# A change to a kernel

A Trainium2 kernel in Tile for eight cores. Each change is traced through the code before it is run; then its result is given, and at the end why.

## The inputs

From the reference program:

~~~python
kernel_name = 'mk_adaln_ffn_d1_seqx_r2_156cc9'
~~~

The reference program's inputs, by name, type and shape, before any split over the cores:

~~~text
x: bfloat16 [8, 512, 1024]
cond_1: bfloat16 [8, 1]
L0_cond_Wq: bfloat16 [1024, 1024]
L0_cond_Wk: bfloat16 [1024, 1024]
L0_cond_Wv: bfloat16 [1024, 1024]
L0_cond_Wo: bfloat16 [1024, 1024]
L0_ffn_weight: bfloat16 [1024, 1024]
L0_ffn_bias: bfloat16 [1024]
~~~

## The kernel

This version passes the check below.

~~~python
import concourse.bass as bass
from concourse import dve_ops
from concourse import mybir
from concourse.libnrt import PhysicalAddress, get_dma_mask_from_physical
from concourse.masks import make_identity
from contextlib import ExitStack
BF = mybir.dt.bfloat16
F16 = mybir.dt.float16
F32 = mybir.dt.float32
I32 = mybir.dt.int32
ALU = mybir.AluOpType
ACTF = mybir.ActivationFunctionType
AX = mybir.AxisListType
ENG = mybir.EngineType
GROUPS = [list(range(8))]
CHIP = ("core_a", "core_b", "hbm")
MAGIC16 = 1536.0
OFF = [0, 512, 1024, 896]
PIECES = [
    (0, 0, 512), (0, 512, 512), (1, 0, 256), (1, 256, 256), (1, 512, 256), (1, 768, 256),
    (2, 0, 256), (2, 256, 256), (2, 512, 256), (2, 768, 256),
    (3, 0, 256), (3, 256, 256), (3, 512, 256), (3, 768, 256),
]
OWN = {
    0: [(0, 0, 512)], 1: [(0, 512, 1024)], 3: [(1, 0, 512)], 5: [(1, 512, 1024)], 6: [(2, 0, 512)], 8: [(2, 512, 1024)],
    10: [(3, 0, 512), (3, 512, 768)], 13: [(3, 768, 1024)],
}
R_LO, R_HI = 1e-10, 1e10
TILES = [0, 1, 3, 2]
LOCAL = 2
def input_shard_spec():
    return {
        "x": (CHIP, None, None),
        "cond_1": (CHIP, None),
        "L0_cond_Wk": (CHIP, None),
        "L0_cond_Wv": (CHIP, None),
        "L0_cond_Wo": (CHIP, None),
        "L0_ffn_weight": (CHIP, None),
    }
def kernel(tc, ins, outs):
    nc = tc.nc
    out = outs[0]
    x_d = ins["x"]
    wq_d = ins["L0_cond_Wq"]
    with ExitStack() as es:
        def sb(name, bufs=1, **kw):
            return es.enter_context(tc.tile_pool(name=name, bufs=bufs, **kw))
        cst = sb("const")
        big = sb("big")
        pp = sb("pp")
        wts = sb("wts", 5)
        mid = sb("mid", 3)
        psg = es.enter_context(tc.tile_pool(name="psg", bufs=2, space=bass.MemoryType.PSUM))
        es.enter_context(tc.manual_schedule(engines={ENG.PE, ENG.DVE, ENG.Activation, ENG.Pool}))
        esA = ExitStack()
        early = esA.enter_context(tc.tile_pool(name="early", bufs=1))
        psA = ExitStack()
        psa = psA.enter_context(tc.tile_pool(name="psa", bufs=6, space=bass.MemoryType.PSUM))
        def gtile(name, shape=(128, 512), dt=F32):
            return psg.tile(list(shape), dt, name=name, tag="g")
        x_sb = big.tile([128, 4, 1024], BF, name="x_sb")
        SRC = {1: "L0_cond_Wk", 2: "L0_cond_Wv", 3: "L0_cond_Wo", 4: "L0_ffn_weight"}
        nat = [early.tile([128, 1024], BF, name=f"nat{i}") for i in range(5)]
        wqn = [early.tile([128, 1024], BF, name=f"wqn{j}") for j in range(LOCAL)]
        def load_shard(i, eng):
            eng.dma_start(nat[i][:], ins[SRC[i]][:, :])
        nc.sync.dma_start(x_sb[:, 0, :], x_d[0, 0:128, :])
        nc.scalar.dma_start(x_sb[:, 1, :], x_d[0, 128:256, :])
        nc.sync.dma_start(x_sb[:, 2, :], x_d[0, 256:384, :])
        def load_pair(j, engs):
            for i in range(2):
                h = 4 * j + 2 * i
                engs[i].dma_start(wqn[j][64 * i:64 * i + 64, :], wq_d[64 * h:64 * h + 64, :])
        load_pair(0, (nc.scalar, nc.sync))
        load_shard(1, nc.sync)
        nc.sync.dma_start(x_sb[:, 3, :], x_d[0, 384:512, :])
        pid = nc.sync.partition_id()
        load_pair(1, (nc.sync, nc.sync))
        nc.sync.dma_start(nat[0][:], wq_d[bass.ds(pid * 128, 128), :])
        cond_bc = cst.tile([128, 1], BF, name="cond_bc")
        bias_bc = cst.tile([128, 1024], BF, name="bias_bc")
        warm = cst.tile([128, 512], BF, name="warm")
        nc.vector.memset(warm[:], 0.0)
        ident = cst.tile([128, 128], BF, name="ident")
        make_identity(nc, ident[:])
        ones = cst.tile([128, 128], F32, name="ones")
        nc.vector.memset(ones[:], 1.0)
        scale = cst.tile([128, 1], F32, name="scale")
        magic16 = cst.tile([128, 1], F32, name="magic16")
        nc.vector.memset(magic16[:], MAGIC16)
        unmagic16 = cst.tile([128, 512], F16, name="unmagic16")
        nc.gpsimd.memset(unmagic16[:], -MAGIC16)
        ident16 = cst.tile([128, 128], F16, name="ident16")
        nc.gpsimd.tensor_copy(ident16[:], ident[:])
        v_sb = big.tile([128, 4, 16, 65], BF, name="v_sb")
        nc.gpsimd.memset(v_sb[:, :, :, 64:65], 1.0)
        nc.gpsimd.dma_start(cond_bc[:], ins["cond_1"][:, :].broadcast_to([128, 1]))
        cmask = cst.tile([128, 512], BF, name="cmask")
        nc.gpsimd.memset(cmask[:], 0.0)
        nc.gpsimd.affine_select(
            out=cmask[:, 384:512], in_=cmask[:, 384:512], pattern=[[-1, 128]], compare_op=ALU.is_ge, fill=-3e38,
            base=0, channel_multiplier=1,
        )
        junk = cst.tile([128, 1], F32, name="junk")
        nc.scalar.activation(junk[:], ones[:, 0:1], ACTF.Exp)
        pwm = gtile("pwm")
        for i in range(6):
            nc.tensor.matmul(pwm[:], lhsT=warm[:, 0:128], rhs=warm[:], start=True, stop=True)
        x_t = mid.tile([128, 8, 512], BF, name="x_t", tag="m")
        w_all = [wts.tile([128, 8, 1024], BF, name=f"w_all{i}", tag="w") for i in range(5)]
        w_t = [early.tile([128, 1024], BF, name=f"w_t{i}") for i in range(5)]
        wq_l = [early.tile([128, 1024], BF, name=f"wq_l{j}") for j in range(LOCAL)]
        def transpose8(dst, src, eng, pt):
            for d in range(8):
                nc.tensor.transpose(pt[:, d * 128:(d + 1) * 128], src[:, d * 128:(d + 1) * 128], ident[:])
            eng(dst, pt[:].rearrange("p (d f) -> p d f", d=8))
        def trA(dst, src, eng):
            transpose8(dst, src, eng, psa.tile([128, 1024], BF, name="ptA", tag="a"))
        def trG(dst, src, eng):
            transpose8(dst, src, eng, gtile("pt", (128, 1024), BF))
        def dve(dst, src):
            nc.vector.tensor_copy(dst, src)
        def act(dst, src):
            nc.scalar.copy(dst, src)
        def v8(ap):
            return ap.rearrange("p (d f) -> p d f", d=8)
        q_t = mid.tile([128, 8, 512], BF, name="q_t", tag="m")
        k_t = mid.tile([128, 8, 512], BF, name="k_t", tag="m")
        def proj_t(dst, w, j):
            pq = gtile("pq")
            for d in range(8):
                nc.tensor.matmul(pq[:], lhsT=w(d), rhs=x_t[:, d, :], start=(d == 0), stop=(d == 7))
            nc.vector.tensor_copy(dst[:, j, :], pq[:])
        asum8 = cst.tile([1, 8], F32, name="asum8")
        alpha = cst.tile([128, 1], F32, name="alpha")
        asum = cst.tile([128, 1], F32, name="asum")
        asum1 = cst.tile([1, 1], F32, name="asum1")
        asum_tot = cst.tile([1, 1], F32, name="asum_tot")
        asum_lo = cst.tile([1, 2], F32, name="asum_lo")
        asum_bf = cst.tile([1, 3], BF, name="asum_bf")
        ones_bf = cst.tile([1, 128], BF, name="ones_bf")
        nc.gpsimd.memset(ones_bf[:], 1.0)
        asum_bc = cst.tile([128, 1], F32, name="asum_bc")
        half = cst.tile([128, 2], F32, name="half")
        p_t = pp.tile([128, 8, 2, 1280], BF, name="p_t", offset=0)
        def piece(i, g):
            return w_all[i][:].rearrange("p r f -> p (r f)")[:, 4096 * g:4096 * g + 4096].rearrange(
                "p (h r f) -> p h r f", h=2, r=8
            )
        def pair_w(i, j):
            w = piece(i, j // 4).rearrange("p h r (e d) -> p h (r e) d", d=4)
            c = 128 * (j % 4)
            return lambda d: w[:, d // 4, c:c + 128, d % 4]
        def K(j):
            proj_t(k_t, pair_w(1, j), j)
        def Q(j):
            proj_t(q_t, (lambda d: wq_l[j][:, d * 128:(d + 1) * 128]) if j < LOCAL else pair_w(0, j), j)
        pv = {}
        def v_mm(t, h, d0=0, d1=8, ps=None):
            if (t, h) not in pv:
                pv[t, h] = gtile("pv")[:] if ps is None else ps("pv")[:, 0, :]
            for d in range(d0, d1):
                nc.tensor.matmul(
                    pv[t, h], lhsT=x_t[:, d, t * 128:(t + 1) * 128],
                    rhs=w_all[2][:, 4 * h:4 * h + 4, d * 128:(d + 1) * 128], start=(d == 0), stop=(d == 7),
                )
            if d1 == 8:
                (act if t or h else dve)(v_sb[:, t, 8 * h:8 * h + 8, 0:64], pv.pop((t, h)).rearrange("p (h e) -> p h e", h=8))
        with tc.collective(
            replica_groups=GROUPS, shared_outs=[*[w[:] for w in w_all], asum8[:]], sems=8,
        ) as cc:
            recv = cc.sems
            def w_send(i):
                inc = cc.remote_dma_broadcast_einops(
                    w_all[i][:], w_t[i][:], remote_sem=recv[i], repeat="R p f -> S p R f"
                )
                cc.wait_inc(recv[i], inc, acquire=[w_all[i][:]])
            def piece_send(i, g):
                sem = recv[i + 6 * g]
                inc = cc.remote_dma_broadcast_einops(
                    piece(i, g), w_t[i][:, 512 * g:512 * g + 512].rearrange("p (h f) -> p h f", h=2),
                    remote_sem=sem, repeat="R p h f -> S p h R f",
                )
                cc.wait_inc(sem, inc, acquire=[piece(i, g)])
            def tr_pieces(i):
                dst = w_t[i][:].rearrange("p (g h e d) -> p g h d e", g=2, h=2, d=4)
                pt = psa.tile([128, 8, 2, 64], BF, name="ptP", tag="a")
                for d in range(8):
                    nc.tensor.transpose(
                        pt[:, d, :, :].rearrange("p g f -> p (g f)"), nat[i][:, d * 128:(d + 1) * 128], ident[:]
                    )
                src = pt[:].rearrange("p (h d) g e -> p g h d e", h=2)
                nc.scalar.copy(dst[:, 0, 0], src[:, 0, 0])
                nc.vector.tensor_copy(dst[:, 0, 1], src[:, 0, 1])
                return lambda: nc.vector.tensor_copy(dst[:, 1], src[:, 1])
            def tr_both(dst, src):
                for h, eng in enumerate((act, dve)):
                    pt = psa.tile([128, 512], BF, name="ptB", tag="a")
                    for d in range(4):
                        nc.tensor.transpose(
                            pt[:, d * 128:(d + 1) * 128], src[:, (4 * h + d) * 128:(4 * h + d + 1) * 128], ident[:]
                        )
                    eng(dst[:, 4 * h:4 * h + 4, :], pt[:].rearrange("p (d f) -> p d f", d=4))
            trA(x_t[:, :, 0:128], x_sb[:, 0, :], dve)
            for t in range(1, 3):
                tr_both(x_t[:, :, t * 128:(t + 1) * 128], x_sb[:, t, :])
            tr_both(v8(wq_l[0]), wqn[0])
            odd_k = tr_pieces(1)
            piece_send(1, 0)
            pq0 = gtile("pq0")
            def q0(c, ds):
                for d in ds:
                    nc.tensor.matmul(
                        pq0[:, c], lhsT=wq_l[0][:, d * 128:(d + 1) * 128], rhs=x_t[:, d, c],
                        start=(d == 0), stop=(d == 7),
                    )
            q0(slice(0, 384), range(5))
            tr_both(x_t[:, :, 384:512], x_sb[:, 3, :])
            q0(slice(0, 384), range(5, 8))
            tr_both(v8(wq_l[1]), wqn[1])
            q0(slice(384, 512), range(8))
            nc.vector.tensor_scalar(scale[:], cond_bc[:], 4.0, 0.125, ALU.min, ALU.mult)
            nc.vector.tensor_copy(q_t[:, 0, :], pq0[:])
            odd_q = tr_pieces(0)
            piece_send(0, 0)
            odd_k()
            piece_send(1, 1)
            odd_q()
            piece_send(0, 1)
            load_shard(2, nc.gpsimd)
            load_shard(4, nc.gpsimd)
            load_shard(3, nc.gpsimd)
            nc.gpsimd.dma_start(bias_bc[:], ins["L0_ffn_bias"][:].unsqueeze(0).broadcast_to([128, 1024]))
            Q(1)
            K(0)
            K(1)
            psA.close()
            psS = ExitStack()
            pss = psS.enter_context(
                tc.tile_pool(name="pss", bufs=3, space=bass.MemoryType.PSUM, reuse_waits="tile")
            )
            def stile(name):
                return pss.tile([128, 2, 512], F32, name=name, tag="s")
            def scores(j):
                for blocks in ((0,), (1, 3), (2,)):
                    s = stile("s")
                    c = 0
                    for kb in blocks:
                        n = 512 - 128 * kb
                        for i in range(2):
                            nc.tensor.matmul(
                                s[:, i, c:c + n],
                                lhsT=k_t[64 * i:64 * i + 64, j, kb * 128:(kb + 1) * 128],
                                rhs=q_t[64 * i:64 * i + 64, j, kb * 128:512],
                                start=True, stop=True,
                            )
                        c += n
                    o = OFF[blocks[0]]
                    nc.scalar.activation(p_t[:, j, :, o:o + c], s[:, :, 0:c], ACTF.Exp, scale=scale[:])
                    for kb in blocks:
                        o = OFF[kb]
                        nc.gpsimd.affine_select(
                            out=p_t[:, j, :, o:o + 128], in_=p_t[:, j, :, o:o + 128],
                            pattern=[[0, 2], [1, 128]], compare_op=ALU.is_ge, fill=0.0, base=0, channel_multiplier=-1,
                        )
            scores(0)
            Q(2)
            K(2)
            scores(1)
            todo = [(i, b) for i in (2, 3, 4) for b in range(16)]
            def dve_blocks(n):
                for _ in range(n):
                    i, b = todo.pop(0)
                    r, c = 32 * (b // 4), 32 * (b % 4)
                    nc.vector.transpose(v8(w_t[i])[c:c + 32, :, r:r + 32], v8(nat[i])[r:r + 32, :, c:c + 32])
            dve_blocks(6)
            for j in range(3, 8):
                if j == 5:
                    nc.vector.tensor_reduce(asum_tot[:], asum8[:], AX.X, ALU.add)
                    rest = asum_tot[:]
                    for i in range(3):
                        nc.vector.tensor_copy(asum_bf[:, i:i + 1], rest)
                        if i < 2:
                            nc.vector.tensor_tensor(asum_lo[:, i:i + 1], rest, asum_bf[:, i:i + 1], ALU.subtract)
                            rest = asum_lo[:, i:i + 1]
                Q(j)
                if j == 3:
                    nc.vector.tensor_reduce(asum[:], nat[4][:], AX.X, ALU.add, apply_absolute_value=True)
                if j == 4:
                    ps_a = pss.tile([128, 512], F32, name="ps_a", tag="s")
                    nc.tensor.matmul(ps_a[0:1, 0:1], lhsT=asum[:], rhs=ones[:, 0:1], start=True, stop=True)
                    nc.vector.tensor_copy(asum1[:], ps_a[0:1, 0:1])
                    inc = cc.remote_dma_broadcast_einops(
                        asum8[:], asum1[:], remote_sem=recv[5], repeat="R p f -> S p (R f)"
                    )
                    cc.wait_inc(recv[5], inc, acquire=[asum8[:]])
                if j == 6:
                    ps_b = pss.tile([128, 512], F32, name="ps_b", tag="s")
                    nc.tensor.matmul(ps_b[:, 0:3], lhsT=ones_bf[:], rhs=asum_bf[:], start=True, stop=True)
                    nc.vector.tensor_reduce(asum_bc[:], ps_b[:, 0:3], AX.X, ALU.add)
                    nc.vector.tensor_scalar(alpha[:], asum_bc[:], 1.0 / (1024.0 * 1024.0), 1e-5, ALU.mult, ALU.max)
                    nc.vector.tensor_scalar(half[:, 0:1], alpha[:], 0.5, None, ALU.mult)
                    nc.vector.tensor_scalar(half[:, 1:2], alpha[:], -0.5, None, ALU.mult)
                dve_blocks(3 if j == 3 else 4)
                if j == 4:
                    w_send(2)
                if j == 6:
                    w_send(3)
                if j == 7:
                    scores(6)
                K(j)
                dve_blocks({3: 3, 7: 8}.get(j, 4))
                if j < 7:
                    scores(j - 1)
            assert not todo
            v_mm(0, 0, 0, 4)
            scores(7)
            v_mm(0, 0, 4, 8)
            nc.vector.tensor_scalar(nat[4][:], w_t[4][:], half[:, 1:2], None, ALU.is_lt)
            nc.vector.scalar_tensor_tensor(
                w_t[4][:], w_t[4][:], half[:, 0:1], nat[4][:], ALU.is_gt, ALU.subtract
            )
            w_send(4)
            v_mm(0, 1)
        esA.close()
        late = sb("late", reuse_waits="tile")
        a_nat = [late.tile([128, 16, 64], BF, name=f"a_nat{t}") for t in range(4)]
        rl = cst.tile([128, 4, 16], F32, name="rl")
        def attend(t):
            for g in range(2):
                po = stile("po")
                pov = po[:, :, 0:260].rearrange("p b (h e) -> p b h e", h=4)
                for h8 in range(8):
                    h = 8 * g + h8
                    for kb in range(t + 1):
                        o = OFF[kb] + (t - kb) * 128
                        nc.tensor.matmul(
                            pov[:, h8 // 4, h8 % 4, :], lhsT=p_t[:, h // 4 + 4 * (h % 2), h % 4 // 2, o:o + 128], rhs=v_sb[:, kb, h, :],
                            start=(kb == 0), stop=(kb == t),
                        )
                gs = slice(8 * g, 8 * g + 8)
                nc.vector.reciprocal(rl[:, t, gs].rearrange("p (b h) -> p b h", b=2), pov[:, :, :, 64])
                nc.vector.tensor_tensor(
                    a_nat[t][:, gs, :].rearrange("p (b h) e -> p b h e", b=2), pov[:, :, :, 0:64],
                    rl[:, t, gs].rearrange("p (b h) -> p b h", b=2).unsqueeze(3).broadcast_to([128, 2, 4, 64]), ALU.mult,
                )
        for t in range(4):
            nc.gpsimd.tensor_tensor(x_sb[:, t, :], x_sb[:, t, :], bias_bc[:], ALU.add)
        a_t = late.tile([128, 8, 512], BF, name="a_t")
        todo = [(t, b) for t in TILES for b in range(16)]
        def a_cols(t):
            return TILES.index(t) * 128
        def a_blocks(n):
            for _ in range(n):
                t, b = todo.pop(0)
                r, c = 32 * (b // 4), 32 * (b % 4)
                nc.vector.transpose(
                    a_t[c:c + 32, :, a_cols(t) + r:a_cols(t) + r + 32],
                    v8(a_nat[t][:].rearrange("p h e -> p (h e)"))[r:r + 32, :, c:c + 32],
                )
        v_mm(1, 0, 0, 3)
        attend(0)
        v_mm(1, 0, 3, 8)
        a_blocks(14)
        v_mm(1, 1, ps=stile)
        v_mm(2, 0)
        attend(1)
        a_blocks(18)
        v_mm(2, 1)
        v_mm(3, 0)
        v_mm(3, 1)
        attend(3)
        attend(2)
        def a_transpose(t):
            transpose8(
                a_t[:, :, a_cols(t):a_cols(t) + 128], a_nat[t][:].rearrange("p h e -> p (h e)"), dve,
                gtile("pt", (128, 1024), BF),
            )
        good = cst.tile([128, 64], F32, name="good")
        cnt = cst.tile([128, 1], F32, name="cnt")
        lf = rl[:].rearrange("p t h -> p (t h)")
        nc.vector.tensor_scalar(good[:], lf, R_HI, None, ALU.is_lt)
        nc.vector.scalar_tensor_tensor(good[:], lf, R_LO, good[:], ALU.is_gt, ALU.mult, accum_out=cnt[:])
        flag = cst.tile([1, 1], I32, name="flag")
        psS.close()
        pw = [[None] * 2 for _ in range(4)]
        psw = es.enter_context(tc.tile_pool(name="psw", bufs=1, space=bass.MemoryType.PSUM, reuse_waits="tile"))
        def wo_mm(t, h, e0=0, e1=8):
            if pw[t][h] is None:
                pw[t][h] = psw.tile([128, 512], F32, name="pw", tag="w", bufs=4)
            for e in range(e0, e1):
                nc.tensor.matmul(
                    pw[t][h][:], lhsT=a_t[:, e, t * 128:(t + 1) * 128],
                    rhs=w_all[3][:, 4 * h:4 * h + 4, e * 128:(e + 1) * 128], start=(e == 0), stop=(e == 7),
                )
        a_blocks(1)
        wo_mm(0, 0)
        wo_mm(0, 1, 0, 1)
        ps_f = psw.tile([128, 256], F32, name="ps_f", tag="f", bufs=2)
        nc.tensor.matmul(ps_f[0:1, 0:1], lhsT=cnt[:], rhs=ones[:, 0:1], start=True, stop=True)
        nc.vector.tensor_scalar(flag[:], ps_f[0:1, 0:1], 8191.5, None, ALU.is_lt)
        qx = [None] * 4
        sc = [None] * 4
        mx = [None] * 4
        qx_t = [None] * 4
        def wo_max(t, h):
            if mx[t] is None:
                mx[t] = late.tile([128, 4], F32, name="mx", bufs=2)
                sc[t] = late.tile([128, 4], F32, name="sc", bufs=4)
            m, s = mx[t], sc[t]
            nc.vector.tensor_reduce(
                m[:, h:h + 1], pw[t][h][:], AX.X, ALU.max, apply_absolute_value=True
            )
            if h == 0:
                nc.vector.tensor_scalar(s[:, 0:1], m[:, 0:1], 1e-5, 1.0 / 127.0, ALU.max, ALU.mult)
            else:
                nc.vector.scalar_tensor_tensor(s[:, 0:1], m[:, h:h + 1], 1.0 / 127.0, s[:, 0:1], ALU.mult, ALU.max)
        a_blocks(2)
        wo_max(0, 0)
        wo_mm(0, 1, 1, 8)
        wo_mm(1, 0, 0, 2)
        a_blocks(2)
        unsafe = nc.values_load(flag[0:1, 0:1], min_val=0, max_val=1)
        with tc.If(unsafe != 0):
            with tc.For_i(0, 2, 1) as odd:
                with tc.For_i(0, 4, 1) as jj:
                    qs = late.tile([128, 512], BF, name="qs")
                    ks = late.tile([128, 512], BF, name="ks")
                    vs = late.tile([128, 4, 3, 65], BF, name="vs")
                    nc.vector.tensor_copy(qs[:].unsqueeze(1), q_t[:, bass.ds(odd * 4 + jj, 1), :])
                    nc.vector.tensor_copy(ks[:].unsqueeze(1), k_t[:, bass.ds(odd * 4 + jj, 1), :])
                    nc.vector.tensor_copy(vs[:], v_sb[:, :, bass.ds(jj * 4 + odd, 3), :])
                    for i in range(2):
                        hs = slice(64 * i, 64 * i + 64)
                        for t in range(4):
                            n = 128 * (t + 1)
                            ps = psw.tile([128, 512], F32, name="ps", tag="f", bufs=2)
                            nc.tensor.matmul(
                                ps[:, 0:n], lhsT=qs[hs, t * 128:n], rhs=ks[hs, 0:n], start=True, stop=True
                            )
                            s2 = late.tile([128, 512], F32, name="s2")
                            nc.vector.scalar_tensor_tensor(
                                s2[:, 0:n], ps[:, 0:n], scale[:], cmask[:, 512 - n:512], ALU.mult, ALU.add
                            )
                            nm = late.tile([128, 1], F32, name="nm")
                            nc.vector.tensor_reduce(nm[:], s2[:, 0:n], AX.X, ALU.max)
                            nc.vector.tensor_scalar(nm[:], nm[:], -1.0, None, ALU.mult)
                            pe = late.tile([128, 512], BF, name="pe")
                            nc.scalar.activation(pe[:, 0:n], s2[:, 0:n], ACTF.Exp, bias=nm[:])
                            pt = gtile("pte", (128, 512), BF)
                            for kb in range(t + 1):
                                ksl = slice(kb * 128, (kb + 1) * 128)
                                nc.tensor.transpose(pt[:, ksl], pe[:, ksl], ident[:])
                            pes = late.tile([128, 512], BF, name="pes")
                            nc.vector.tensor_copy(pes[:, 0:n], pt[:, 0:n])
                            po = psw.tile([128, 65], F32, name="pof", tag="f", bufs=2)
                            for kb in range(t + 1):
                                nc.tensor.matmul(
                                    po[:], lhsT=pes[:, kb * 128:(kb + 1) * 128], rhs=vs[:, kb, 2 * i, :],
                                    start=(kb == 0), stop=(kb == t),
                                )
                            rf = late.tile([128, 1], F32, name="rf")
                            nc.vector.reciprocal(rf[:], po[:, 64:65])
                            nc.vector.tensor_scalar(
                                a_nat[t][:, bass.ds(jj * 4 + odd + 2 * i, 1), :], po[:, 0:64].unsqueeze(1), rf[:], None, ALU.mult
                            )
            for t in range(4):
                a_transpose(t)
            wo_mm(0, 0)
            wo_max(0, 0)
            wo_mm(0, 1)
            wo_mm(1, 0, 0, 2)
        os_w = wts.tile([128, 8, 1024], BF, name="os_w", tag="w")
        rcv = [
            wts.tile([128, 8, 1024], BF, name="rcv0", tag="w"),
            wts.tile([128, 8, 1024], BF, name="rcv1", tag="w"),
            pp.tile([128, 8, 1024], BF, name="rcv2", offset=0),
            pp.tile([128, 8, 1024], BF, name="rcv3", offset=16384),
        ]
        def quant(t):
            s = sc[t]
            nc.vector.reciprocal(s[:, 1:2], s[:, 0:1])
            qx[t] = [late.tile([128, 512], F16, name=f"qx{i}", bufs=2) for i in range(2)]
            for h in range(2):
                nc.scalar.activation(qx[t][h][:], pw[t][h][:], ACTF.Identity, scale=s[:, 1:2], bias=magic16[:])
        def saturate(dst, src):
            nc.vector.custom_op(
                dve_ops.TENSOR_ADD_SAT, out=dst.rearrange("p e f -> p (e f)"), in0=src.rearrange("p e f -> p (e f)"),
                in1=unmagic16[:, 0:128 * src.shape[1]], s0=127.0, s1=-128.0,
            )
        def tq(t, h):
            if h == 0:
                qx_t[t] = [late.tile([128, 4, 128], BF, name=f"qx_t{i}", bufs=2) for i in range(2)]
            pt = gtile("ptq", (128, 4, 128), F16)
            for e in range(4):
                nc.tensor.transpose(pt[:, e, :], qx[t][h][:, e * 128:(e + 1) * 128], ident16[:])
            saturate(qx_t[t][h][:], pt[:])
            if h == 1:
                nc.vector.tensor_tensor(sc[t][:, 2:3], sc[t][:, 0:1], alpha[:], ALU.mult)
        pf = {}
        def ffn_mm(t, c, n, es=range(8), first=True, last=True):
            if (t, c) not in pf:
                pf[t, c] = psw.tile([128, n], F32, name="pf", tag="f", bufs=2)
            for i, e in enumerate(es):
                nc.tensor.matmul(
                    pf[t, c][:], lhsT=lhs_q(t, e), rhs=w_all[4][:, c // 128:(c + n) // 128, e * 128:(e + 1) * 128],
                    start=first and i == 0, stop=last and i == len(es) - 1,
                )
        def lhs_q(t, e):
            per = 8 // len(qx_t[t])
            return qx_t[t][e // per][:, e % per, :]
        def ffn_out(t, c, n):
            nc.vector.scalar_tensor_tensor(
                os_w[:, t, c:c + n], pf[t, c][:], sc[t][:, 2:3], x_sb[:, TILES[t], c:c + n], ALU.mult, ALU.add,
            )
        def ffn(t, c, n):
            ffn_mm(t, c, n)
            ffn_out(t, c, n)
        def ffn_split(t, c, n, halves=(0, 1)):
            cuts = {2: (0, 4, 6, 8), 1: (0, 6, 8)}[len(halves)]
            for i, (lo, hi) in enumerate(zip(cuts, cuts[1:])):
                ffn_mm(t, c, n, range(lo, hi), first=lo == 0, last=hi == 8)
                if i < len(halves):
                    tq(t + 1, halves[i])
            ffn_out(t, c, n)
        wo_max(0, 1)
        quant(0)
        wo_mm(1, 0, 2, 8)
        a_blocks(3)
        wo_max(1, 0)
        wo_mm(1, 1, 0, 5)
        tq(0, 0)
        wo_mm(1, 1, 5, 8)
        tq(0, 1)
        a_blocks(1)
        wo_max(1, 1)
        quant(1)
        a_blocks(5)
        ffn(0, 0, 512)
        a_blocks(2)
        ffn(0, 512, 512)
        wo_mm(2, 0, 0, 5)
        a_blocks(2)
        tq(1, 0)
        wo_mm(2, 0, 5, 8)
        tq(1, 1)
        wo_max(2, 0)
        wo_mm(2, 1)
        a_blocks(4)
        wo_max(2, 1)
        quant(2)
        pf[1, 0] = psw.tile([128, 256], F32, name="pf", tag="w", bufs=4)
        a_blocks(1)
        ffn(1, 0, 256)
        a_blocks(2)
        ffn(1, 256, 256)
        a_blocks(2)
        ffn_split(1, 512, 256, (0,))
        pf[1, 768] = psw.tile([128, 256], F32, name="pf", tag="w", bufs=4)
        a_blocks(2)
        ffn_split(1, 768, 256, (1,))
        a_blocks(2)
        ffn(2, 0, 256)
        a_blocks(1)
        ffn(2, 256, 256)
        assert not todo
        wo_mm(3, 0)
        wo_max(3, 0)
        pw[3] = [pw[3][0]]
        for q in range(2):
            p = psw.tile([128, 256], F32, name="pwq", tag="w", bufs=4)
            pw[3].append(p)
            for e in range(8):
                nc.tensor.matmul(
                    p[:], lhsT=a_t[:, e, 384:512], rhs=w_all[3][:, 4 + 2 * q:6 + 2 * q, e * 128:(e + 1) * 128],
                    start=(e == 0), stop=(e == 7),
                )
            wo_max(3, 1 + q)
        s3 = sc[3]
        nc.vector.reciprocal(s3[:, 1:2], s3[:, 0:1])
        o3 = [pw[3][0][:, 0:256], pw[3][0][:, 256:512], pw[3][1][:], pw[3][2][:]]
        q3 = [late.tile([128, 256], F16, name=f"q3{i}") for i in range(4)]
        qx_t[3] = [late.tile([128, 2, 128], BF, name=f"q3t{i}") for i in range(4)]
        pt3 = [None] * 4
        def act_round(i):
            nc.scalar.activation(q3[i][:], o3[i], ACTF.Identity, scale=s3[:, 1:2], bias=magic16[:])
        def dve_round(i):
            nc.vector.tensor_scalar(q3[i][:], o3[i], s3[:, 1:2], MAGIC16, ALU.mult, ALU.add)
        def t_chunk(i):
            pt3[i] = gtile("ptq3", (128, 2, 128), F16)
            for e in range(2):
                nc.tensor.transpose(pt3[i][:, e, :], q3[i][:, e * 128:(e + 1) * 128], ident16[:])
        def e_chunk(i):
            saturate(qx_t[3][i][:], pt3[i][:])
        act_round(0)
        act_round(1)
        act_round(3)
        dve_round(2)
        ffn(2, 512, 256)
        ffn_mm(2, 768, 256, range(4), last=False)
        t_chunk(2)
        e_chunk(2)
        ffn_mm(2, 768, 256, range(4, 6), first=False, last=False)
        t_chunk(0)
        e_chunk(0)
        ffn_mm(2, 768, 256, range(6, 8), first=False)
        ffn_mm(3, 0, 256, (4, 5), last=False)
        t_chunk(1)
        ffn_out(2, 768, 256)
        e_chunk(1)
        ffn_mm(3, 0, 256, (0, 1), first=False, last=False)
        t_chunk(3)
        e_chunk(3)
        nc.vector.tensor_tensor(s3[:, 2:3], s3[:, 0:1], alpha[:], ALU.mult)
        pf[3, 256] = psw.tile([128, 256], F32, name="pf", tag="w", bufs=4)
        ffn_mm(3, 256, 256, (4, 5, 0, 1), last=False)
        ffn_mm(3, 0, 256, (2, 3, 6, 7), first=False)
        ffn_out(3, 0, 256)
        ffn_mm(3, 256, 256, (2, 3, 6, 7), first=False)
        ffn_out(3, 256, 256)
        ffn(3, 512, 256)
        ffn(3, 768, 256)
        def rows(t):
            return slice(TILES[t] * 128, TILES[t] * 128 + 128)
        with tc.collective(replica_groups=GROUPS, shared_outs=[r[:] for r in rcv], sems=len(PIECES)) as cc:
            for arm in tc.SwitchCoreId([ENG.Pool, ENG.SP], n=128):
                rank = arm.logical % 8
                chip = [PhysicalAddress.from_phys(arm.pa.phys - arm.pa.pnc + c, node_id=arm.node_id_4) for c in range(8)]
                root = next(p for p in chip if p.to_logical() == arm.logical - rank)
                if rank == 0:
                    cc.wait_entry_barrier(synchronizes=[r[:] for r in rcv])
                    total = sum(
                        get_dma_mask_from_physical(p.phys, root.phys).bit_count() for p in chip if p.phys != root.phys
                    )
                    for i, (t, c, n) in enumerate(PIECES):
                        for to, lo, hi in OWN.get(i, ()):
                            nc.sync.dma_start(out[0, rows(to), lo:hi], os_w[:, to, lo:hi])
                        cc.wait_inc(cc.sems[i], total, acquire=[rcv[t][:, :, c:c + n]])
                        nc.sync.dma_start(
                            out[1:8, rows(t), c:c + n].rearrange("b p f -> p b f"), rcv[t][:, 1:8, c:c + n]
                        )
                else:
                    for i, (t, c, n) in enumerate(PIECES):
                        cc.remote_dma(
                            rcv[t][:, rank, c:c + n], os_w[:, t, c:c + n], remote_sem=cc.sems[i],
                            pid=root.pnc, routing_id=root.rid,
                            dma_engine_mask=get_dma_mask_from_physical(arm.pa.phys, root.phys),
                        )
~~~

## The check

Each version is built for the chip and then run in the instruction-level simulator with its race detector on. The run must end, and the outputs must be finite and agree with the reference within bounds. A version can fail by a data race, a semaphore race, a deadlock, NaN or inf, wrong values, a read of memory that it has not written, or a refusal by the build. The simulator fills memory that was never written with NaN and refuses most reads of bytes that still belong to an earlier tile. Tile gives a tile its slot at its first write; tiles of one tag take their slots in the order in which the code first writes them, while other ready work may be reordered; a deadlock over slots is found when the kernel is built. The race detector takes semaphore waits and drains, with what follows from them, as order. Queue order serves between TensorE's matmuls and transposes, except in the row-tile case below; on another engine it does not order a compute instruction's write after an earlier compute instruction's read, whatever the distance. It also counts as data races, when nothing orders them, two engines on one PSUM bank and 32-partition quadrant, reads included; two matmuls from different row tiles of one tiling mode into one bank and quadrant; and two Pool instructions in which different Q7 cores both read or both write the same 16 partitions, the cores being counted from each operand's start partition. A wait on an engine's compute instruction covers its earlier compute instructions. Most reads of SBUF or PSUM bytes last written under another tensor's name are refused, padding included.

## Change 1, to the kernel above

~~~diff
--- before.py
+++ after.py
@@ -393,6 +393,7 @@
                     pw[t][h][:], lhsT=a_t[:, e, t * 128:(t + 1) * 128],
                     rhs=w_all[3][:, 4 * h:4 * h + 4, e * 128:(e + 1) * 128], start=(e == 0), stop=(e == 7),
                 )
+        pw[0][0] = gtile("pw")
         a_blocks(1)
         wo_mm(0, 0)
         wo_mm(0, 1, 0, 1)
~~~

### Trace

1. One hunk, one line: `pw[0][0] = gtile("pw")` stands before `a_blocks(1)` and `wo_mm(0, 0)`. The accumulator of tile 0, half 0 moves from pool `psw`, tag "w" (4 slots), to pool `psg`, tag "g" (2 slots). Shape stays [128, 512] F32, one 2 KiB bank. No semaphore, index or loop bound changes.

2. Name and shape. `wo_mm` tests `if pw[t][h] is None`, so the "w" allocation is skipped for (0,0) and all eight matmuls write `pw[0][0][:]`, with `start=(e == 0)` on the first. `wo_max(0, 0)` and `quant(0)` read `pw[t][h][:]`, the same object. The 512 columns are all written before the first read.

3. Bank budget. Before `psS.close()`: g 2 + s 3×2 = 8 banks. After: g 2 + w 4 + f 2 = 8. Neither `bufs` changes, so the total stays at the eight banks the Trainium skill gives in its PSUM page.

4. Which slot does the new g tile get? The g tiles before it are the pv's of (2,1), (3,0), (3,1). The third-last is already gone; pv(3,0) is emptied by `act` into `v_sb`, pv(3,1) likewise. Both copies depend only on matmuls earlier on PE and sit in ACT's queue ahead of `quant(0)`. `wo_mm(0, 0)` waits for one of them, with no path back to itself.

5. Does holding one g slot starve the fallback? `pw[0][0]` lives from `wo_mm(0, 0)` to `quant(0)`, which comes after `tc.If(unsafe != 0)`. Inside, `pt = gtile("pte", ...)` occurs 2×4 = 8 times per body. Tile allocates from free slots, so these take the remaining one. First trip, i=0, t=0: one transpose, then `nc.vector.tensor_copy(pes[:, 0:n], pt[:, 0:n])` frees it. t=1: PE does the `ps` matmul, its transposes wait for that copy, which stands earlier on DVE than anything the second pte feeds. Last, i=1, t=3: the same. No two ptes must be live together.

6. A strictly rotating choice would make the second pte wait for `quant(0)` behind the If, a cycle. Allocation from a pool of free slots excludes this: the held slot is simply not offered. The suspicion rests on an allocator other than the described one.

7. `a_transpose(t)` for t = 0..3 also takes a g tile each: eight transposes, then a `dve` copy. With one free slot transpose t+1 waits for copy t; DVE has those copies in order with nothing between that needs later PE work. Then `wo_mm(0, 0)` rewrites the held tile and `wo_max(0, 0)` rereads it; tracked accesses order PE's write after the earlier DVE read.

8. After the If: `quant(0)` is ACT's read of `pw[0][0]`. `tq(0, 0)` takes the other g slot; `tq(0, 1)` takes whichever is freed, by `saturate` of the first or by `quant(0)`. Neither needs `tq(0, 1)`. g tiles that are live together sit in different banks, so ACT reading and PE writing do not meet in a bank and quadrant.

9. Tag "w" shifts by one. Order of first writes: pw01, pw10, pw11, pw20 fill slots 0–3. pw21 takes slot 0 after `quant(0)`. pf[1,0] takes slot 1 after `quant(1)`; pf[1,768] takes slot 2, also freed there. pw30 needs pw20, released by `quant(2)`; the first pwq needs pw21, also `quant(2)`; the second needs pf[1,0], read by `ffn_out(1, 0, 256)`; pf[3,256] needs pf[1,768], read by `ffn_out(1, 768, 256)`. Every releaser stands earlier in program order than the waiter.

10. Slot 3 of "w" is now first written by pw20 rather than pw11, over a bank of the closed `pss`. The last `pss` readers are the DVE operations of `attend(2)`, long before. Each tile reads only columns it wrote: 512 for pw20, 256 for pf and pwq, so no stale name is read.

11. Values: the same lhsT, rhs, order and flags accumulate in a bank of their own; a `first_mm` there clears no other open group, as the other g slot is another bank.

12. Riskiest is the held g slot across the If; it closes on the `pes` copy, which frees the second slot before each next pte. All slot waits point backwards and no read meets foreign bytes, so a pass is forecast, with a slot deadlock at build as the residual.

Verdict before the run: it passes the check (chance of passing: 85 in 100).

### Result

The version deadlocked.

~~~text
concourse.bass_interp.DeadlockException: Deadlock detected!
Tile pte_1108 (needed by I-1069, BassTileLoopBlock from kernel.py::426) is waiting for a slot of tag 'g' of pool 'psg' (bufs=2); only 1 of that tag's slots is held (by pw_1021), but this control-flow block can't start until as many are free as its body uses.
If the tiles on a line above must be live at the same time, raise bufs= for their tag or give some of them another tag.
Core 0 deadlocked waiting for tile slot pte_1108 (space=PSUM, bytes=262144, tag=Some("g_psg_110")) in instruction I-1069
Core 0, ins I-1268, InstMatmult from kernel.py::115 deadlocked waiting for instruction I-1116, InstTensorScalarPtr from kernel.py::465 to complete in instruction I-1268
Core 0, ins I-1268, InstMatmult from kernel.py::115 deadlocked waiting for instruction I-1253, InstMatmult from kernel.py::454 to start in instruction I-1268
Core 0, ins I-1268, InstMatmult from kernel.py::115 deadlocked waiting for instruction I-1069, BassTileLoopBlock from kernel.py::426 to start in instruction I-1268
Core 0, ins I-1269, InstMatmult from kernel.py::115 deadlocked waiting for instruction I-1200, InstTensorScalarPtr from kernel.py::465 to complete in instruction I-1269
Core 0, ins I-1269, InstMatmult from kernel.py::115 deadlocked waiting for instruction I-1253, InstMatmult from kernel.py::454 to start in instruction I-1269
Core 0, ins I-1269, InstMatmult from kernel.py::115 deadlocked waiting for instruction I-1268, InstMatmult from kernel.py::115 to start in instruction I-1269
~~~

## Trying a fix

The message says that the loop block I-1069 cannot start for pte_1108: tag "g" of "psg" has bufs=2, pw_1021 holds one, and a control-flow block starts only when as many are free as its body uses. `pw[0][0] = gtile("pw")` set this off. It is first written by `wo_mm(0, 0)` before `tc.If` and last read by `quant(0)` behind it, while the body writes eight `gtile("pte", ...)` tiles, enough to use both slots. The held slot can never be freed first. This repair keeps "g" out of the block while the accumulator stays in "g". Tag "f" suits: its only tile before the block, `ps_f`, is released by the `flag` operation. The four "pt" tiles of `a_transpose` stand in the same If, so they move too.

~~~diff
--- before.py
+++ after.py
@@ -375,5 +375,5 @@
             transpose8(
                 a_t[:, :, a_cols(t):a_cols(t) + 128], a_nat[t][:].rearrange("p h e -> p (h e)"), dve,
-                gtile("pt", (128, 1024), BF),
+                psw.tile([128, 1024], BF, name="pt", tag="f", bufs=2),
             )
         good = cst.tile([128, 64], F32, name="good")
@@ -449,5 +449,5 @@
                             pe = late.tile([128, 512], BF, name="pe")
                             nc.scalar.activation(pe[:, 0:n], s2[:, 0:n], ACTF.Exp, bias=nm[:])
-                            pt = gtile("pte", (128, 512), BF)
+                            pt = psw.tile([128, 512], BF, name="pte", tag="f", bufs=2)
                             for kb in range(t + 1):
                                 ksl = slice(kb * 128, (kb + 1) * 128)
~~~

No tile of tag "g" is written first inside the If, so `pw_1021` may stay live across it. Tag "f" already served the block with both slots. Now ps, pte and pof take turns: pof waits for the read of ps, the next ps for the `pes` copy, the next pte for the read of pof, all earlier in the code. Each tile fits 2 KiB, so eight banks remain. The residual risk is another slot wait that this deadlock hid. Chance of passing: 90 in 100.

The patched version passed the check.

The run confirms that the held slot of tag "g" was the fault and that the code builds and passes with both hunks in place; the patched version was not run on a chip. The patch cures the fault for the check and keeps the accumulator in "g". It gives up slack in the fallback, where `ps`, `pte` and `pof` now share two slots. That `a_transpose` had to move as well is not proven, since no run tested either hunk alone.

## Why change 1 failed

The rule that decides the case is that a control-flow block whose body itself first writes all its tiles of a tag can't start until as many of that tag's slots are free as its body uses, however few of its tiles are live together. It comes from the message, and it fits Tile's scheduling of a block as one discrete unit. A tile held across the block can therefore starve it even where straight-line code would recycle one slot.

Before the change the accumulator sat in tag "w". No tile of that tag is first written inside the If, and no tile of "g" was held across it.

On a chip. The build stops while the instructions are being ordered, so no program exists and nothing reaches a chip.

The trace in hindsight. Step 5 found the right place: `pw[0][0]` held across the If while `gtile("pte", ...)` needs slots. It closed on "Tile allocates from free slots, so these take the remaining one" and "No two ptes must be live together". That treats the body as straight-line code. Step 6 imagined a cycle through `quant(0)`, but tied it to a rotating allocator and dismissed it. Step 7 reused the one-slot argument for `a_transpose`, and step 12 rested the forecast on it; its "All slot waits point backwards" is false, since the loop's wait points forward to `quant(0)`.

What was not checked is how a block gets its slots. The printed code gave everything else: two slots in "psg", a body that allocates more tiles of the tag than that, and a holder whose last read follows the block. The patched version leaves the holder in place and takes the block's own tiles out of the tag.

To carry over. When a tile is moved to another tag, check whether it stays live across an If or loop whose body uses that tag: where the body itself first writes all its tiles of the tag, as many of the tag's slots as the body uses must be free at entry, even if its tiles could recycle one slot in straight-line code.
